# A change to a kernel

A Trainium2 kernel in raw Bass. Each change is traced through the code before it is run; then its result is given, and at the end why.

## The inputs

From the reference program:

~~~python
kernel_name = 'mk_gnn_resnorm_d2_gnn_r8_8e4340'
~~~

The reference program's inputs, by name, type and shape:

~~~text
x: float32 [6250, 256]
src: int32 [106250]
dst: int32 [106250]
edge_attr_256: float32 [106250, 256]
L0_gnn_W1: float32 [256, 256]
L0_gnn_b1: float32 [256]
L0_gnn_W2: float32 [256, 256]
L0_gnn_b2: float32 [256]
L0_gnn_bn1_gamma: float32 [256]
L0_gnn_bn1_beta: float32 [256]
L0_gnn_bn1_mean: float32 [256]
L0_gnn_bn1_var: float32 [256]
L0_gnn_bn2_gamma: float32 [256]
L0_gnn_bn2_beta: float32 [256]
L0_gnn_bn2_mean: float32 [256]
L0_gnn_bn2_var: float32 [256]
L1_gnn_W1m: float32 [256, 256]
L1_gnn_b1m: float32 [256]
L1_gnn_W2m: float32 [256, 256]
L1_gnn_b2m: float32 [256]
L1_gnn_W1u: float32 [256, 512]
L1_gnn_b1u: float32 [512]
L1_gnn_W2u: float32 [512, 256]
L1_gnn_b2u: float32 [256]
L1_gnn_gamma: float32 [256]
L1_gnn_beta: float32 [256]
~~~

## The kernel

This version passes the check below. Parts that the changes do not touch are left out, as marked.

~~~python
from contextlib import ExitStack
import numpy as np
import concourse.bass as bass
from concourse import mybir
ALU = mybir.AluOpType
ACT = mybir.ActivationFunctionType
AX_X = mybir.AxisListType.X
F32 = mybir.dt.float32
F32R = mybir.dt.float32r
I32 = mybir.dt.int32
P = 128
D = 256
KD = D // P
TILES = 8
PAIRS = TILES // 2
# ... lines 16 to 19 left out
ROUND = 16
PER_ROUND = ROUND // PAIRS
ERING = 8
AHEAD = 3
# ... lines 24 to 42 left out
def groups(eng, body, first, stop):
    for i in range(first):
        for q in range(PER_ROUND):
            body(i, q)
    with eng.Fori(0, stop - first) as r:
        for q in range(PER_ROUND):
            body(r + first, q)
def known(n):
    return isinstance(n, int)
def build(nc, x, xT, src, dst, edge, edgeT, w1T, w2T, w1m, w2mT, w1u, w2u, vt, vr, out):
# ... lines 53 to 55 left out
    G = -(-E // GROUP)
    T = G * TILES
    M = G * PAIRS
# ... lines 59 to 65 left out
    assert M == ROUND * C and G > full and KH == 2 * KD and G <= 512 and CHUNK % 2 == 0 and N % 2 == 0
    chunks = [(c * CHUNK, min(CHUNK, N - c * CHUNK)) for c in range(C)]
    need = [min(G, PER_ROUND * (c + 1) + 1) for c in range(C)]
# ... lines 69 to 81 left out
    def groups_needed(c):
        return need[c] if known(c) else PER_ROUND * c + PER_ROUND + 1
# ... lines 84 to 88 left out
    z_dram = nc.dram_tensor("z_scratch", [G, P, AHEAD * D], F32, kind="Internal").ap()
    with ExitStack() as ctx:
        def sb(name, shape, dt=F32):
            return ctx.enter_context(nc.sbuf_tensor(name, shape, dt))
        def sem(name):
            return ctx.enter_context(nc.semaphore(name))
        def sems(name, n):
            return [sem(f"{name}{i}") for i in range(n)]
        bank = [ctx.enter_context(nc.psum_tensor(f"bank{i}", [P, 512], F32)) for i in range(8)]
        acc = sb("acc", [P, KD + 1, NPAD])
        e_all = sb("e_all", [P, ERING, 2 * D])
        e_sb = [e_all[:, s, :].rearrange("p (t d) -> p t d", d=D) for s in range(ERING)]
        eT_sb = [e_all[:, s, 0:KD * (2 * P if s % PAIRS < 2 else P)].rearrange("p (k e) -> p k e", k=KD)
                 for s in range(ERING)]
        m_all = sb("m_all", [P, ROUND, 2, D + 4])
        m_sb = [m_all[:, s, :, 0:D] for s in range(ROUND)]
        with ExitStack() as first:
            def sb_first(name, shape):
                return first.enter_context(nc.sbuf_tensor(name, shape, F32))
            ez_sb = [sb_first(f"ez{s}", [P, KD, AHEAD * P]) for s in range(2)]
            zc_sb = [sb_first(f"zc{s}", [P, AHEAD * D]) for s in range(2)]
# ... lines 110 to 150 left out
        flat = node[:].rearrange("p i n -> p (i n)")
        dst_i = flat[:, 0:T].rearrange("p (g u) -> p g u", u=TILES).bitcast(I32)
        TB = -(-T // P)
        ends_f = [flat[:, (1 + i) * TB * P:(2 + i) * TB * P] for i in range(2)]
        ends_i = [e.bitcast(I32) for e in ends_f]
        w2mT_sb = node[:, 6, :].rearrange("p (k m) -> p k m", k=KD)
        w1u_sb = node[:, 7:9, :]
        b2u_row = node[0:1, 9, 0:D].rearrange("a (k p) -> a k p", k=KD)
        win_f, late = node[0:1, 10, 0:G], node[0:1, 10, 128:128 + G]
        assert 3 * TB * P <= 6 * 2 * D and G <= 128
        def vec(name, k):
            return vt_sb[:, VT.index(name), k:k + 1]
        def row(name, rows):
            i = len(VR) if name == "b2u" else VR.index(name)
            return vr_sb[0:rows, i, :].unsqueeze(1).broadcast_to([rows, BLK, D])
        dst_in, vt_in, consts_in, ends_in, lists_in = map(sem, ("dst_in", "vt_in", "consts_in", "ends_in", "lists_in"))
        src_first, src_rest = sem("src_first"), sem("src_rest")
        consts_made = sem("consts_made")
        tiny = sem("tiny")
        win_ready, win_spread, extent_ready, counted, general_made = map(
            sem, ("win_ready", "win_spread", "extent_ready", "counted", "general_made"))
        lists_float, lists_turned, lists_made, rows_spread = map(
            sem, ("lists_float", "lists_turned", "lists_made", "rows_spread"))
# ... lines 174 to 180 stand in the diff
        waited = sem("waited")
        gen_go, gen_added, gen_rel, gen_sel, gen_seg, gen_copied, gen_turned, gen_acc = map(
            sem, ("gen_go", "gen_added", "gen_rel", "gen_sel", "gen_seg", "gen_copied", "gen_turned", "gen_acc"))
        (xt_in, a_h, a_xc, a_f, a_z1, a_g, a_z2, a_t, a_u, a_uT, a_rs, a_x1, a_x1T, a_x1Ts, a_xab, a_y, a_yr, a_clear,
         a_dev, xab_out, y_out) = map(sem, (
            "xt_in", "a_h", "a_xc", "a_f", "a_z1", "a_g", "a_z2", "a_t", "a_u", "a_uT", "a_rs", "a_x1", "a_x1T",
            "a_x1Ts", "a_xab", "a_y", "a_yr", "a_clear", "a_dev", "xab_out", "y_out"))
        (xa_in, xb_in, b_q, b_v0, b_v, b_g0, b_g, b_w, b_r, b_s, b_nb, b_o, b_dev, o_out) = map(sem, (
            "xa_in", "xb_in", "b_q", "b_v0", "b_v", "b_g0", "b_g", "b_w", "b_r", "b_s", "b_nb", "b_o", "b_dev", "o_out"))
        block = ctx.enter_context(nc.Block())
        def first_edge(g):
            return E - GROUP if g >= full else g * GROUP
        def edge_rows(n):
            g, j = divmod(n, PAIRS)
            rows = edge[first_edge(g):first_edge(g) + GROUP, :].rearrange("(p u) d -> p u d", u=TILES)
            return rows[:, 2 * j:2 * j + 2, :]
        def edge_columns(g, first, last):
            e0 = first_edge(g)
            return edgeT[:, e0 + first * P:e0 + last * P].rearrange("(k p) e -> p k e", p=P)
        def ends(array, first, last):
            return array[first * GROUP:last * GROUP].rearrange("(g p u) -> p g u", p=P, u=TILES)
        def last_ends(array):
            return array[E - GROUP:E].rearrange("(p u) -> p u", u=TILES)
        def nodes_T(array, c):
            n0, w = chunks[c]
            return array.rearrange("(k p) n -> p k n", p=P)[:, :, n0:n0 + w]
        def node_rows(array, c):
            n0, w = chunks[c]
# ... lines 209 to 216 stand in the diff
            return 16 * (2 * i + s // ERING + 1)
        def e_used_again(i, s):
            each = 32 if s % PAIRS == 2 else 16
            return each * (2 * i) + each * (s // ERING + 1) + 16 * (M // ERING)
        def m_used(i):
            return 32 * i + 32
        def m_used_again(i):
            return 32 * i + 32 + 32 * (M // ROUND)
        def ez_used(i, q):
            return 32 * i + 16 * (q // 2 + 1)
        @block.sync
        def _(sp):
            sp.dma_start(src_p[:, 0:2, :], ends(src, 0, 2)).then_inc(src_first, 16)
            sp.dma_start(vt_sb[:], vt).then_inc(vt_in, 16)
            for n in range(ERING):
                sp.dma_start(e_sb[n], edge_rows(n)).then_inc(e_in[n], 16)
            sp.dma_start(w1m_sb[:], w1m.rearrange("(k p) m -> p k m", p=P)).then_inc(consts_in, 16)
            for g in range(2):
                sp.dma_start(ez_sb[g][:], edge_columns(g, TILES - AHEAD, TILES)).then_inc(ez_in[g], 16)
            for tile, array in ((w1T_sb, w1T), (w2T_sb, w2T), (w2mT_sb, w2mT), (w1u_sb, w1u), (w2u_sb, w2u)):
                sp.dma_start(tile[:], array.rearrange("(k p) m -> p k m", p=P)).then_inc(consts_in, 16)
            sp.dma_start(vr_sb[:, 0:len(VR), :], vr.partition_broadcast(P)).then_inc(consts_in, 16)
            sp.dma_start(b2u_row[:], vt[:, VT.index("b2u"):VT.index("b2u") + 1, :].rearrange("p a k -> a k p"),
                         allow_slow_non_contiguous=True).then_inc(consts_in, 16)
            sp.dma_start(src_p[:, 2:full, :], ends(src, 2, full)).then_inc(src_rest, 16)
            sp.dma_start(src_p[:, full, :], last_ends(src)).then_inc(src_rest, 16)
            def load_again(n):
                g, j = divmod(n, PAIRS)
                slot = n % ERING
                if j < 3:
                    sp.dma_start(eT_sb[slot], edge_columns(g, 2 * j, 2 * j + (2 if j < 2 else 1))).then_inc(e_in[slot], 16)
                if j == 2:
                    sp.wait_ge(z_out[g % 2], 16 * (g // 2 + 1))
                    sp.dma_start(e_all[:, slot, D:2 * D], z_dram[g, :, 0:D]).then_inc(e_in[slot], 16)
                if j == 3:
                    sp.dma_start(e_all[:, slot, :], z_dram[g, :, D:3 * D]).then_inc(e_in[slot], 16)
# ... lines 253 to 259 stand in the diff
                    sp.dma_start(ez_sb[(g + 1) % 2][:], edge_columns(g + 1, TILES - AHEAD, TILES)
                                 ).then_inc(ez_in[(g + 1) % 2], 16)
                if j == 3 and 1 <= g <= G:
                    sp.wait_ge(z_kept, g)
                    sp.dma_start(z_dram[g - 1], zc_sb[(g - 1) % 2][:]).then_inc(z_out[(g - 1) % 2], 16)
            def edges_second(n):
                g, j = divmod(n, PAIRS)
                if n + ERING < M:
                    if j < 3:
                        sp.wait_ge(z_made, 3 * g + j + 1)
                    if j >= 2:
                        sp.wait_ge(z_put, 2 * g + j - 1)
                    load_again(n + ERING)
            def node_a(i, s):
                if (c := due(A_AT, -10, i, s)) is not None:
                    if c:
                        sp.wait_ge(a_h, c)
                        sp.wait_ge(a_xc, c)
                    else:
                        sp.wait_ge(lists_made, 2)
                    sp.dma_start(xt_n[:, :, 0:chunks[c][1]], nodes_T(xT, c)).then_inc(xt_in, 16)
                if (c := due(A_AT, 18, i, s)) is not None:
                    rows = chunks[c][1] // 2
                    sp.wait_ge(a_xab, 2 * (c + 1))
                    sp.dma_start(node_rows(xa_dram, c), xa_n[0:rows, :, :]).then_inc(xab_out, 16)
                    sp.dma_start(node_rows(xb_dram, c), xb_n[0:rows, :, :]).then_inc(xab_out, 16)
                if (c := due(A_AT, 22, i, s)) is not None:
                    sp.wait_ge(a_yr, c + 1)
                    sp.dma_start(node_rows(y_dram, c), y_n[0:chunks[c][1] // 2, :, :]).then_inc(y_out, 16)
            def node_b(i, s):
                for offset, done, tile, array, loaded in ((0, b_r, xa_l, xa_dram, xa_in), (8, b_s, xb_l, xb_dram, xb_in)):
                    if (c := due(B_AT, offset, i, s)) is not None:
                        if c:
                            sp.wait_ge(done, c)
                        else:
                            sp.wait_ge(xab_out, 32 * C)
                        sp.dma_start(tile[0:chunks[c][1] // 2, :, :], node_rows(array, c)).then_inc(loaded, 16)
                if (c := due(B_AT, 35, i, s)) is not None:
# ... lines 298 to 304 stand in the diff
            is_general = sp.value_load(general[0:1, 0:1], min_val=0, max_val=1)
            with sp.If(is_general > 0):
                for n in range(PAIRS * (G + 1)):
                    edges_first(n)
                for n in range(A_END + 1):
                    node_a(*divmod(n, ROUND))
                prefill()
                for n in range(M):
                    edges_second(n)
                for n in range(B_END + 1):
                    node_b(*divmod(n, ROUND))
            with sp.Else():
                for n in range(A_END + 1):
                    edges_first(n)
                    node_a(*divmod(n, ROUND))
                prefill()
                for n in range(B_END + 1):
                    edges_second(n)
                    node_b(*divmod(n, ROUND))
            sp.wait_ge(o_out, 16 * C)
        @block.gpsimd
        def _(pool):
            def gather(table, sources, n):
                g, j = divmod(n, PAIRS)
                for t in range(2):
                    pool.indirect_dma_start(
                        out=m_sb[n % ROUND][:, t, :], out_offset=None, in_=table,
# ... lines 332 to 344 left out
            for n in range(2 * PAIRS, M):
# ... lines 346 to 348 left out
            pool.wait_ge(lists_made, 2)
            pool.wait_ge(pair_summed, M)
            pool.wait_ge(y_out, 16 * C)
            for n in range(M):
                if n >= ROUND:
                    pool.wait_ge(added, M + n - ROUND + 1)
                gather(y_dram, src_u, n)
        @block.scalar
        def _(act):
            whole = full * TILES
            blocks, left = divmod(whole, P)
            act.dma_start(win_i[:, 0:full], dst[0:full * GROUP].rearrange("(a g e) -> a g e", a=1, e=GROUP)[:, :, 0],
                          allow_slow_non_contiguous=True).then_inc(dst_in, 16)
            act.dma_start(win_i[:, full:G], dst[E - GROUP:E - GROUP + 1].rearrange("(a b) -> a b", a=1)
                          ).then_inc(dst_in, 16)
            act.dma_start(dst_i[:, full, :], last_ends(dst)).then_inc(dst_in, 16)
            act.dma_start(dst_i[:, 0:full, :], ends(dst, 0, full)).then_inc(dst_in, 16)
            for array, tile in ((src, ends_i[0]), (dst, ends_i[1])):
                act.dma_start(tile[:, 0:blocks * P].rearrange("t (b p) -> t b p", p=P),
                              array[0:blocks * P * P].rearrange("(b t p) -> t b p", t=P, p=P)).then_inc(lists_in, 16)
                act.dma_start(tile[0:left, blocks * P:(blocks + 1) * P],
                              array[blocks * P * P:whole * P].rearrange("(t p) -> t p", p=P)).then_inc(lists_in, 16)
                act.dma_start(tile[left:left + TILES, blocks * P:(blocks + 1) * P],
                              array[E - GROUP:E].rearrange("(t p) -> t p", p=P)).then_inc(lists_in, 16)
            act.wait_ge(acc_zero, 1)
            act.copy(acc[:], zero[:].unsqueeze(2).broadcast_to([P, KD + 1, NPAD])).then_inc(acc_zero, 1)
            act.wait_ge(w_fused, 1)
            for k in range(KD):
                act.copy(wmu_sb[:, k, :], bank[k][:]).then_inc(w_kept, 1)
            act.copy(bmu_hi[:], bank[6][0:1, :]).then_inc(w_kept, 1)
            act.wait_ge(bn_made, 1)
            act.wait_ge(general_made, 1)
            is_general = act.value_load(general[0:1, 0:1], min_val=0, max_val=1)
            def node_a(i, s):
                if (c := due(A_AT, 0, i, s)) is not None:
                    w = span(c)[1]
                    act.wait_ge(xt_in, 16 * c + 16)
                    if later(c):
                        act.wait_ge(a_u, c)
                    for k in range(KD):
                        last = act.activation(xc_n[:, k, 0:w], xt_n[:, k, 0:w], ACT.Identity, bias=bn_c[:, 1, k:k + 1])
                    last.then_inc(a_xc, 1)
                if (c := due(A_AT, 1, i, s)) is not None:
                    w = span(c)[1]
                    act.wait_ge(a_h, c + 1)
                    if later(c):
                        act.wait_ge(a_z1, c)
                    for k in range(KD):
                        last = act.activation(f_n[:, k, 0:w], h_n[:, k, 0:w], ACT.Identity,
                                              bias=bn_c[:, 0, k:k + 1], scale=bn_s[:, 0, k:k + 1])
                    last.then_inc(a_f, 1)
                if (c := due(A_AT, 4, i, s)) is not None:
                    w = span(c)[1]
                    act.wait_ge(a_z1, c + 1)
                    if later(c):
                        act.wait_ge(a_z2, c)
                    for k in range(KD):
                        last = act.activation(g_n[:, k, 0:w], node_bank(c, 0)[:, k * CHUNK:k * CHUNK + w], ACT.Gelu,
# ... lines 407 to 418 left out
                if (c := due(A_AT, 17, i, s)) is not None:
                    w = span(c)[1]
                    act.wait_ge(a_x1T, c + 1)
                    if later(c):
                        act.wait_ge(a_y, c)
                    act.copy(x1T_n[:, :, 0:w],
                             node_bank(c, 1)[:, 0:KD * CHUNK].rearrange("p (k n) -> p k n", n=CHUNK)[:, :, 0:w]
                             ).then_inc(a_x1Ts, 1)
            def node_b(i, s):
                for half, (offset, made, done) in enumerate(((4, b_v0, b_g0), (8, b_v, b_g))):
                    if (c := due(B_AT, offset, i, s)) is not None:
                        w = span(c)[1]
                        act.wait_ge(made, c + 1)
                        if later(c):
                            act.wait_ge(b_w, c)
                        for k in range(KD):
                            last = act.activation(g2_n[:, half, k, 0:w], bank[3][:, k * CHUNK:k * CHUNK + w],
                                                  ACT.Gelu, bias=vec(("b1u_lo", "b1u_hi")[half], k))
                        last.then_inc(done, 1)
                if (c := due(B_AT, 33, i, s)) is not None:
                    rows = span(c)[1] // 2
                    act.wait_ge(b_nb, c + 1)
                    if later(c):
                        act.wait_ge(o_out, 16 * c)
                    for b in range(BLK):
# ... lines 444 to 459 stand in the diff
                    act.wait_ge(taken, ROUND * i + s - ZBANKS + 1)
                lo = D if s % PAIRS == 2 else 0
                if lo:
                    act.wait_ge(z_made, 3 * (PER_ROUND * i + s // PAIRS) + 3)
                act.copy(z_bank(s)[:, lo:2 * D], e_all[:, s % ERING, lo:2 * D]).then_inc(z_put, 1)
            def gelu(i, s):
                act.wait_ge(added, M + ROUND * i + s + 1)
                if not (known(i) and ROUND * i + s < ZBANKS):
                    act.wait_ge(pair_summed, M + ROUND * i + s - ZBANKS + 1)
                act.activation(m_hi[s % ZBANKS][:], z_bank(s)[:], ACT.Gelu).then_inc(act_high, 1)
                act.activation(z_bank(s)[:], z_bank(s)[:], ACT.Gelu).then_inc(act_made, 1)
            def copy_sums(first, i, q):
                h = PER_ROUND * i + q
                act.wait_ge(pair_summed, first + PAIRS * h + PAIRS)
                if not (known(h) and first == 0 and h < 2):
                    act.wait_ge(sum_turned, first // PAIRS + h - 1)
                act.copy(sum_n[q % 2][:], bank[q % 2][0:WIN, 0:D + 1]).then_inc(sum_copied, 1)
# ... lines 477 to 489 stand in the diff
                if not known(i) or i * ROUND + s < M:
                    if j == 1:
                        put_z(i, s + 1, act_low)
                    gelu(i, s)
                    if j == 1:
                        put_z(i, s + 2, act_low)
                before = (i, q - 2) if q >= 2 else (i - 1, q - 2 + PER_ROUND)
                if j == 0 and (not known(i) or 0 <= PER_ROUND * before[0] + before[1] < G):
                    copy_sums(M, *before)
# ... lines 499 to 506 stand in the diff
                for j in range(PAIRS):
                    s = PAIRS * q + j
                    act.wait_ge(gen_added, ROUND * i + s + 1)
                    act.activation(m_sb[s], m_sb[s], ACT.Gelu).then_inc(act_made, 1)
            with act.If(is_general > 0):
                groups(act, relu_general, 1, C)
                rounds(act, node_a, *LOOP_A, A_END)
# ... lines 514 to 519 stand in the diff
        def _(pe):
            pe.wait_ge(win_ready, 1)
            pe.matmul(bank[7][:, 0:G], ones[0:1, :], win_f[:], start=True, stop=True).then_inc(win_spread, 1)
            pe.wait_ge(extent_ready, 1)
            pe.matmul(bank[6][:, 0:1], ones[:], extent[:, 2:3], start=True, stop=True).then_inc(counted, 1)
            pe.wait_ge(consts_made, 5)
            for i in range(2):
                pe.wait_ge(lists_float, i + 1)
                for b in range(TB):
                    tiles = min(P, T - b * P)
                    last = pe.transpose(bank[2 + 2 * i + b // 4][:, b % 4 * P:b % 4 * P + tiles],
                                        ends_f[i][0:tiles, b * P:(b + 1) * P], ident[0:tiles, 0:tiles])
                last.then_inc(lists_turned, 1)
            pe.wait_ge(consts_in, 16 * 8)
            pe.wait_ge(vt_in, 16)
            pe.wait_ge(general_made, 1)
            for i in range(KD):
                for k in range(KD):
                    pe.matmul(bank[i][:], w2mT_sb[:, k, i * P:(i + 1) * P], w1u_sb[:, k, :],
                              start=(k == 0), stop=(k == KD - 1))
            for k in range(KD):
                last = pe.matmul(bank[6][0:1, :], vec("b2m", k), w1u_sb[:, k, :], start=(k == 0), stop=(k == KD - 1))
            last.then_inc(w_fused, 1)
            pe.wait_ge(lists_made, 2)
            pe.matmul(bank[7][:, 0:D], ones[0:1, :], b2u_row[:].rearrange("a k p -> a (k p)"), start=True, stop=True
                      ).then_inc(rows_spread, 1)
            pe.wait_ge(w_kept, KD + 3)
            is_general = pe.value_load(general[0:1, 0:1], min_val=0, max_val=1)
            def dense(psum, weights, values, w):
                for i in range(KD):
                    for k in range(KD):
                        last = pe.matmul(psum[:, i * CHUNK:i * CHUNK + w], weights[:, k, i * P:(i + 1) * P],
                                         values[:, k, 0:w], start=(k == 0), stop=(k == KD - 1))
                return last
            def node_a(i, s):
# ... lines 555 to 561 stand in the diff
                if (c := due(A_AT, 5, i, s)) is not None:
                    pe.wait_ge(a_g, c + 1)
                    dense(node_bank(c, 0), w2T_sb, g_n, span(c)[1]).then_inc(a_z2, 1)
                if (c := due(A_AT, 9, i, s)) is not None:
                    rows = span(c)[1] // 2
                    pe.wait_ge(a_u, c + 1)
                    if later(c) and not (known(c) and c == C - 1):
                        pe.wait_ge(a_yr, c)
                    for b in range(BLK):
                        for k in range(KD):
                            last = pe.transpose(node_bank(c, 1)[0:rows, b * D + k * P:b * D + (k + 1) * P],
                                                u_n[:, k, b * rows:(b + 1) * rows], ident[:])
                    last.then_inc(a_uT, 1)
                if (c := due(A_AT, 15, i, s)) is not None:
                    rows = span(c)[1] // 2
                    pe.wait_ge(a_x1, c + 1)
                    for b in range(BLK):
                        for k in range(KD):
                            last = pe.transpose(node_bank(c, 1)[:, k * CHUNK + b * rows:k * CHUNK + (b + 1) * rows],
                                                x1_n[0:rows, b, k * P:(k + 1) * P], ident[0:rows, 0:rows])
                    last.then_inc(a_x1T, 1)
                if (c := due(A_AT, 18, i, s)) is not None:
                    rows = span(c)[1] // 2
# ... lines 585 to 590 left out
            def node_b(i, s):
                for half, (offset, made) in enumerate(((3, b_v0), (7, b_v))):
                    if (c := due(B_AT, offset, i, s)) is not None:
# ... lines 594 to 600 left out
                        for f in range(KD):
                            psum = bank[3][:, f * CHUNK:f * CHUNK + w]
# ... lines 603 to 608 left out
                for b in range(BLK):
                    if (c := due(B_AT, 11 + b, i, s)) is not None:
# ... lines 611 to 613 left out
                        for k in range(KH):
                            last = pe.matmul(bank[3][0:rows, b * D:(b + 1) * D],
# ... lines 616 to 620 left out
                for k in range(KD):
                    last = pe.matmul(psum[:, TURN + k * WIN:TURN + (k + 1) * WIN], sums[:, k * P:(k + 1) * P],
                                     ident[0:WIN, 0:WIN], start=True, stop=True, is_transpose=True, skip_group_check=True)
                if degrees:
                    last = pe.matmul(psum[:, TURN + KD * WIN:512], sums[:, D:D + 1].broadcast_to([WIN, P]),
                                     ident[0:WIN, 0:WIN], start=True, stop=True, skip_group_check=True)
                return last
            def tile_sums(psum, selection, slot, u):
                return pe.matmul(psum[:, 0:D + 1], selection[:, u, :].bitcast(F32), m_all[:, slot, u % 2, 0:D + 1],
                                 start=(u == 0), stop=(u == TILES - 1), skip_group_check=True)
            def sum_all_windows(h, q):
                pe.sem_inc(gen_go, 1)
                with pe.Fori(0, NW) as k:
                    n = h * NW + k
                    pe.wait_ge(gen_sel, n + 1)
                    pe.wait_ge(gen_acc, n + 1)
                    for u in range(TILES):
                        last = tile_sums(bank[0], sel[0], PAIRS * q + u // 2, u)
                    last.then_inc(gen_seg, 1)
                    pe.wait_ge(gen_copied, n + 1)
                    turn_sums(bank[0], sum_n[0], True).then_inc(gen_turned, 1)
                pe.wait_ge(gen_seg, (h + 1) * NW)
                pe.sem_inc(pair_summed, PAIRS)
# ... lines 644 to 657 stand in the diff
                pe.wait_ge(act_made, ROUND * i + s + 1)
                if j == 0:
                    pe.wait_ge(sel_made, g + 1)
                    if not (known(g) and g < 2):
                        pe.wait_ge(acc_done, g - 1)
                for u in (2 * j, 2 * j + 1):
                    last = tile_sums(bank[q % 2], sel[q % 2], s, u)
                last.then_inc(pair_summed, 1)
            def turn_group(first, i, q):
                h = first + PER_ROUND * i + q
                pe.wait_ge(sum_copied, h + 1)
                if first:
                    pe.wait_ge(acc_done, h)
                turn_sums(bank[2 if first else q % 2], sum_n[q % 2], first == 0).then_inc(sum_turned, 1)
            def product(i, s, taken):
                pe.wait_ge(e_in[s % ERING], e_used_again(i, s))
                if not (known(i) and ROUND * i + s < ZBANKS):
                    pe.wait_ge(taken, ROUND * i + s - ZBANKS + 1)
                for t in range(2 if s % PAIRS < 2 else 1):
                    for k in range(KD):
                        last = pe.matmul(z_bank(s)[:, t * D:(t + 1) * D], eT_sb[s % ERING][:, k, t * P:(t + 1) * P],
                                         w1m_sb[:, k, :], start=(k == 0), stop=(k == KD - 1))
                last.then_inc(z_made, 1)
            def sums_split(i, s):
                q, j = divmod(s, PAIRS)
                h = G + PER_ROUND * i + q
# ... lines 684 to 690 left out
                for t in range(2):
                    u = 2 * j + t
                    for part in (m_lo, m_hi):
                        last = pe.matmul(bank[q % 2][:, 0:D], sel[q % 2][:, u, :], part[s % ZBANKS][:, t * D:(t + 1) * D],
# ... lines 695 to 697 left out
            def first_pass(i, s):
                q, j = divmod(s, PAIRS)
                if not known(i) or i * ROUND + s < M:
# ... lines 701 to 703 left out
                before = (i, q - 1) if q else (i - 1, PER_ROUND - 1)
                if j == 1 and (not known(i) or 0 <= PER_ROUND * before[0] + before[1] < G):
                    turn_group(0, *before)
                node_a(i, s)
            def second_pass(i, s):
                q, j = divmod(s, PAIRS)
                if j < 3 and (not known(i) or i * ROUND + s < M):
                    product(i, s, act_low)
                earlier = (i, s - 4) if s >= 4 else (i - 1, s - 4 + ROUND)
                if not known(i) or 0 <= ROUND * earlier[0] + earlier[1] < M:
                    sums_split(*earlier)
                before = (i, 0) if q == 3 else (i - 1, q + 1)
                if j == 0 and (not known(i) or 0 <= PER_ROUND * before[0] + before[1] < G):
                    turn_group(G, *before)
                node_b(i, s)
            def sums_general(i, q):
                for a in range(AHEAD):
                    ahead(i, q, a)
                pe.wait_ge(act_made, ROUND * i + PAIRS * (q + 1))
                sum_all_windows(PER_ROUND * i + q, q)
            def products_general(i, q):
                for j in range(3):
                    product(i, PAIRS * q + j, gen_added)
                pe.wait_ge(act_made, M + ROUND * i + PAIRS * (q + 1))
                sum_all_windows(G + PER_ROUND * i + q, q)
            def banks_left():
                pe.wait_ge(a_t, C)
                pe.wait_ge(a_yr, C)
                pe.wait_ge(z_kept, G)
# ... lines 733 to 743 left out
        def _(dve):
# ... lines 745 to 754 left out
            def rsqrt_guess(y, v, t, variance):
                yield dve.tensor_scalar(v, variance, EPS, None, ALU.add)
                yield dve.tensor_scalar(t.bitcast(I32), v.bitcast(I32), 1, None, ALU.logical_shift_right)
                yield dve.tensor_scalar(y.bitcast(I32), t.bitcast(I32), -1.0, RSQRT_GUESS, ALU.mult, ALU.add)
            def newton(y, v, t):
                yield dve.tensor_tensor(t, y, y, ALU.mult)
                yield dve.scalar_tensor_tensor(out=t, in0=t, scalar=-0.5, in1=v, op0=ALU.mult, op1=ALU.mult)
                yield dve.scalar_tensor_tensor(out=y, in0=t, scalar=1.5, in1=y, op0=ALU.add, op1=ALU.mult)
# ... lines 763 to 788 left out
            dve.tensor_tensor(bn_c[:, 1, :], bn_t[:, 1, :], v["bn2_beta"], ALU.add).then_inc(bn_made, 1)
# ... lines 790 to 803 left out
            link(dve.tensor_copy(win_bc[:], bank[7][:, 0:G]))
# ... lines 805 to 814 left out
            dve.tensor_scalar(general[:], bank[6][:, 0:1], 1.0, None, ALU.min).then_inc(general_made, 1)
            if repeated:
                link(dve.tensor_tensor(rel_p[:, G - 1, :], rel_p[:, G - 1, :], repeat_p[:], ALU.add))
# ... lines 818 to 823 left out
            for i, to in enumerate((src_u, rel_u)):
                dve.wait_ge(lists_turned, i + 1)
                flat_to = to[:].rearrange("p g u -> p (g u)")
                dve.tensor_copy(flat_to[:, 0:4 * P], bank[2 + 2 * i][:])
                link(dve.tensor_copy(flat_to[:, 4 * P:T], bank[3 + 2 * i][:, 0:T - 4 * P]))
            link(from_window(rel_u))
            if repeated:
                link(dve.tensor_tensor(rel_u[:, G - 1, :], rel_u[:, G - 1, :], repeat_u[:], ALU.add))
            dve.sem_inc(lists_made, 2)
            dve.wait_ge(w_kept, KD + 1)
            dve.tensor_tensor(bmu_lo[:], bank[6][0:1, :], bmu_hi[:].bitcast(F32), ALU.subtract).then_inc(w_kept, 1)
            dve.wait_ge(rows_spread, 1)
            dve.tensor_copy(vr_sb[:, len(VR), :], bank[7][:, 0:D]).then_inc(w_kept, 1)
# ... lines 837 to 841 left out
            def selection(rel, first, i, q):
                h = first + PER_ROUND * i + q
                if not (known(h) and h < 2):
                    dve.wait_ge(pair_summed, PAIRS * h - PAIRS)
                g = PER_ROUND * i + q
                positions = rel[:, g, :] if known(g) else rel[:, bass.ds(g, 1), :].rearrange("p a u -> p (a u)")
                select(q % 2, positions.unsqueeze(2)).then_inc(sel_made, 1)
            def accumulate(psum, w, rows, done):
                at_w = acc[:, 0:rows, bass.ds(w, WIN)]
                dve.tensor_tensor(at_w, at_w, psum[:, TURN:TURN + rows * WIN].rearrange("p (k n) -> p k n", n=WIN),
                                  ALU.add).then_inc(done, 1)
            def accumulate_group(first, i, q, rows):
                h = first + PER_ROUND * i + q
                g = PER_ROUND * i + q
                w = dve.value_load(win_i[0:1, g:g + 1] if known(g) else win_i[0:1, bass.ds(g, 1)], min_val=0, max_val=N - 1)
                dve.wait_ge(sum_turned, h + 1)
                if not (known(h) and h < 1):
                    dve.wait_ge(acc_done, h)
                accumulate(bank[2 if first else q % 2], w, rows, acc_done)
            def all_windows(rel, first, i, q, rows):
                g = PER_ROUND * i + q
                h = first + g
                if not (known(h) and h < 1):
                    dve.wait_ge(acc_done, h)
                dve.tensor_tensor(rel_k[:], rel[:, bass.ds(g, 1), :].rearrange("p a u -> p (a u)"),
                                  win_bc[:, bass.ds(g, 1)].broadcast_to([P, TILES]), ALU.add).then_inc(gen_rel, 1)
                with dve.Fori(0, NW) as k:
                    n = h * NW + k
                    dve.wait_ge(gen_rel, h * (NW + 1) + k + 1)
                    select(0, rel_k[:].unsqueeze(2)).then_inc(gen_sel, 1)
                    dve.wait_ge(gen_sel, n + 1)
                    dve.tensor_scalar(rel_k[:], rel_k[:], float(-WIN), None, ALU.add).then_inc(gen_rel, 1)
                    dve.wait_ge(gen_seg, n + 1)
                    dve.tensor_copy(sum_n[0][:], bank[0][0:WIN, 0:D + 1]).then_inc(gen_copied, 1)
                    dve.wait_ge(gen_turned, n + 1)
                    accumulate(bank[0], k * WIN, rows, gen_acc)
# ... lines 878 to 886 stand in the diff
                if j < 3:
                    dve.wait_ge(z_made, 3 * g + j + 1)
                if j >= 2:
                    dve.wait_ge(z_put, 2 * g + j - 1)
                dve.wait_ge(m_in[s], m_used_again(i))
                z = z_bank(s)[:].rearrange("p (t d) -> p t d", d=D)
                dve.tensor_tensor(z if in_place else m_sb[s], z, m_sb[s], ALU.add).then_inc(done, 1)
            def low_part(i, s):
                dve.wait_ge(act_high, ROUND * i + s + 1)
                dve.wait_ge(act_made, M + ROUND * i + s + 1)
                dve.tensor_tensor(m_lo[s % ZBANKS][:], z_bank(s)[:], m_hi[s % ZBANKS][:].bitcast(F32), ALU.subtract
                                  ).then_inc(act_low, 1)
            def statistics(values, rows, at=0):
                for b in range(BLK):
                    last = dve.bn_stats(st_n[0:rows, b, :], values(b))
                yield last
                apart()
                for b in range(BLK):
                    last = dve.bn_aggr(mv_n[0:rows, at + b, :], st_n[0:rows, b, :])
                yield last
            def deviation(rows, first, at=slice(0, BLK)):
                y, v, t = rs_n[0:rows, at], ve_n[0:rows, at], nt_n[0:rows, at]
                if first:
# ... lines 910 to 917 left out
            def node_a(i, s):
                if (c := due(A_AT, 0, i, s)) is not None:
# ... lines 920 to 925 left out
                    dve.scalar_tensor_tensor(out=h_n[:, :, 0:w], in0=xt_n[:, :, 0:w], scalar=2.0,
                                             in1=acc[:, 0:KD, nodes(c)], op0=ALU.mult, op1=ALU.add).then_inc(a_h, 1)
# ... lines 928 to 942 left out
                if (c := due(A_AT, 7, i, s)) is not None:
# ... lines 944 to 946 left out
                    dve.tensor_tensor(h_n[:, :, 0:w],
                                      node_bank(c, 0)[:, 0:KD * CHUNK].rearrange("p (k n) -> p k n", n=CHUNK)[:, :, 0:w],
                                      h_n[:, :, 0:w], ALU.add).then_inc(a_t, 1)
                if (c := due(A_AT, 8, i, s)) is not None:
# ... lines 951 to 953 left out
                    for k in range(KD):
                        last = dve.scalar_tensor_tensor(out=u_n[:, k, 0:w], in0=h_n[:, k, 0:w], scalar=bn_s[:, 1, k:k + 1],
                                                        in1=xc_n[:, k, 0:w], op0=ALU.mult, op1=ALU.add)
# ... lines 957 to 971 left out
                for to, name, offset in ((xa_n, "b2u", 15), (xb_n, "beta", 16)):
                    if (c := due(A_AT, offset, i, s)) is not None:
# ... lines 974 to 977 left out
                        dve.tensor_tensor(to[0:rows, :, :], x1_n[0:rows, :, :], row(name, rows), ALU.add).then_inc(a_xab, 1)
                if (c := due(A_AT, 20, i, s)) is not None:
# ... lines 980 to 983 left out
                    dve.tensor_tensor(y_n[0:rows, :, :], node_bank(c, 1)[0:rows, :].rearrange("p (b d) -> p b d", d=D),
                                      row("b1m", rows), ALU.add).then_inc(a_yr, 1)
            def node_b(i, s):
# ... lines 987 to 995 left out
                if (c := due(B_AT, 13, i, s)) is not None:
# ... lines 997 to 1001 left out
                    dve.tensor_tensor(r_n[0:rows, :, :], bank[3][0:rows, :].rearrange("p (b d) -> p b d", d=D),
                                      xa_l[0:rows, :, :], ALU.add).then_inc(b_r, 1)
# ... lines 1004 to 1025 left out
                if (c := due(B_AT, 21, i, s)) is not None:
# ... lines 1027 to 1030 left out
                    for b in range(BLK):
                        last = dve.scalar_tensor_tensor(out=s_n[0:rows, b, :], in0=r_n[0:rows, b, :],
                                                        scalar=rs_n[0:rows, b:b + 1], in1=xb_l[0:rows, b, :],
                                                        op0=ALU.mult, op1=ALU.add)
# ... lines 1035 to 1044 left out
            def second_pass_general(i, q):
# ... lines 1046 to 1048 left out
                dve.sem_inc(added, PAIRS)
            def first_pass(i, s):
                q, j = divmod(s, PAIRS)
                if not known(i) or i * ROUND + s < M:
                    add_edges(i, s)
                before = (i, q - 1) if q else (i - 1, PER_ROUND - 1)
                if j == 3 and (not known(i) or 0 <= PER_ROUND * before[0] + before[1] < G):
                    accumulate_group(0, *before, KD + 1)
                after = (i, q + 1) if q + 1 < PER_ROUND else (i + 1, 0)
                if j == 2 and (not known(i) or PER_ROUND * after[0] + after[1] < G):
                    selection(rel_p, 0, *after)
                node_a(i, s)
            def second_pass(i, s):
                q, j = divmod(s, PAIRS)
                if not known(i) or i * ROUND + s < M:
                    add_rows(i, s, True, added)
                earlier = (i, s - 1) if s else (i - 1, ROUND - 1)
                if not known(i) or 0 <= ROUND * earlier[0] + earlier[1] < M:
                    low_part(*earlier)
                if j == 0 and (not known(i) or PER_ROUND * i + q < G):
                    selection(rel_u, G, i, q)
                before = (i, 0) if q == 3 else (i - 1, q + 1)
                if j == 1 and (not known(i) or 0 <= PER_ROUND * before[0] + before[1] < G):
                    accumulate_group(G, *before, KD)
# ... lines 1073 to 1114 left out
~~~

## The check

Each version is built for the chip and then run in the instruction-level simulator with its race detector on. The run must end, and the outputs must be finite and agree with the reference within bounds. A version can fail by a data race, a semaphore race, a deadlock, NaN or inf, wrong values, a read of memory that it has not written, or a refusal by the build. The simulator fills memory that was never written with NaN and refuses most reads of bytes that still belong to an earlier tile.

## Change 1, to the kernel above

~~~diff
--- before.py
+++ after.py
@@ -174,7 +174,8 @@
         bn_made, acc_zero, w_fused, w_kept = map(sem, ("bn_made", "acc_zero", "w_fused", "w_kept"))
         e_in, m_in = sems("e_in", ERING), sems("m_in", ROUND)
         ez_in, z_out = sems("ez_in", 2), sems("z_out", 2)
-        z_ahead, z_kept, z_put = map(sem, ("z_ahead", "z_kept", "z_put"))
+        z_ahead0, z_ahead, z_kept0, z_kept, z_put = map(sem, ("z_ahead0", "z_ahead", "z_kept0", "z_kept", "z_put"))
+        e_moved = sem("e_moved")
         added, act_made, act_high, act_low, z_made = map(sem, ("added", "act_made", "act_high", "act_low", "z_made"))
         sel_made, pair_summed, sum_copied, sum_turned, acc_done = map(
             sem, ("sel_made", "pair_summed", "sum_copied", "sum_turned", "acc_done"))
@@ -209,8 +210,9 @@
             return array[n0:n0 + w, :].rearrange("(b p) d -> p b d", b=BLK)
         def z_bank(s):
             return bank[4 + s % ZBANKS]
-        def ahead_bank(q):
-            return bank[4 + 2 * (q % 2):6 + 2 * (q % 2)]
+        def e_bank(s):
+            return bank[4 + s % 2]
+        ahead_bank = bank[6:8]
         def node_bank(c, i):
             return bank[(4 if known(c) and c == C - 1 else 2) + i]
         def e_used(i, s):
@@ -253,7 +255,7 @@
             def edges_first(n):
                 g, j = divmod(n, PAIRS)
                 if n + ERING < M:
-                    sp.wait_ge(added, n + 1)
+                    sp.wait_ge(e_moved, n + 1)
                     sp.dma_start(e_sb[n % ERING], edge_rows(n + ERING)).then_inc(e_in[n % ERING], 16)
                 if j == 0 and 1 <= g < G - 1:
                     sp.wait_ge(z_ahead, g)
@@ -298,7 +300,7 @@
                     sp.wait_ge(b_o, c + 1)
                     sp.dma_start(node_rows(out, c), o_n[0:chunks[c][1] // 2, :, :]).then_inc(o_out, 16)
             def prefill():
-                sp.wait_ge(added, M)
+                sp.wait_ge(e_moved, M)
                 for n in range(ERING):
                     load_again(n)
             sp.wait_ge(general_made, 1)
@@ -444,16 +446,22 @@
                         last = act.activation(o_n[0:rows, b, :], s_n[0:rows, b, :], ACT.Identity,
                                               bias=nb_n[0:rows, b:b + 1], scale=rs_n[0:rows, BLK + b:BLK + b + 1])
                     last.then_inc(b_o, 1)
+            def move_edges(i, s):
+                act.wait_ge(e_in[s % ERING], e_used(i, s))
+                if not (known(i) and ROUND * i + s < 2):
+                    act.wait_ge(added, ROUND * i + s - 1)
+                act.copy(e_bank(s)[:], e_all[:, s % ERING, :]).then_inc(e_moved, 1)
             def relu(i, s):
                 act.wait_ge(added, ROUND * i + s + 1)
                 act.activation(m_sb[s], m_sb[s], ACT.Relu).then_inc(act_made, 1)
-            def keep_z(i, q):
-                act.wait_ge(z_ahead, PER_ROUND * i + q + 1)
+            def keep_two(i, q):
+                act.wait_ge(z_ahead0, PER_ROUND * i + q + 1)
                 if not (known(i) and PER_ROUND * i + q < 2):
                     act.wait_ge(z_out[q % 2], 32 * i + 16 * (q // 2))
-                first, second = ahead_bank(q)
-                act.copy(zc_sb[q % 2][:, 0:2 * D], first[:])
-                act.copy(zc_sb[q % 2][:, 2 * D:3 * D], second[:, 0:D]).then_inc(z_kept, 1)
+                act.copy(zc_sb[q % 2][:, 0:2 * D], ahead_bank[0][:]).then_inc(z_kept0, 1)
+            def keep_third(i, q):
+                act.wait_ge(z_ahead, PER_ROUND * i + q + 1)
+                act.copy(zc_sb[q % 2][:, 2 * D:3 * D], ahead_bank[1][:, 0:D]).then_inc(z_kept, 1)
             def put_z(i, s, taken):
                 act.wait_ge(e_in[s % ERING], e_used_again(i, s))
                 if not (known(i) and ROUND * i + s < ZBANKS):
@@ -477,13 +485,17 @@
             def first_pass(i, s):
                 if not known(i) or i * ROUND + s < M:
                     relu(i, s)
+                after = (i, s + 2) if s + 2 < ROUND else (i + 1, s + 2 - ROUND)
+                if not known(i) or ROUND * after[0] + after[1] < M:
+                    move_edges(*after)
                 q, j = divmod(s, PAIRS)
+                if j == 3 and (not known(i) or PER_ROUND * i + q < G):
+                    keep_two(i, q)
                 before = (i, q - 1) if q else (i - 1, PER_ROUND - 1)
                 if not known(i) or 0 <= PER_ROUND * before[0] + before[1] < G:
                     if j == 0:
+                        keep_third(*before)
                         copy_sums(0, *before)
-                    if j == 2:
-                        keep_z(*before)
                 node_a(i, s)
             def second_pass(i, s):
                 q, j = divmod(s, PAIRS)
@@ -499,8 +511,10 @@
                 node_b(i, s)
             def relu_general(i, q):
                 for j in range(PAIRS):
+                    move_edges(i, PAIRS * q + j)
                     relu(i, PAIRS * q + j)
-                keep_z(i, q)
+                keep_two(i, q)
+                keep_third(i, q)
             def gelu_general(i, q):
                 for j in range(2, PAIRS):
                     put_z(i, PAIRS * q + j, gen_added)
@@ -514,6 +528,8 @@
                 groups(act, gelu_general, 1, C)
                 rounds(act, node_b, *LOOP_B, B_END)
             with act.Else():
+                move_edges(0, 0)
+                move_edges(0, 1)
                 rounds(act, first_pass, *LOOP_A, A_END)
                 rounds(act, second_pass, *LOOP_B, B_END)
         @block.tensor
@@ -555,7 +571,7 @@
                 if (c := due(A_AT, 2, i, s)) is not None:
                     pe.wait_ge(a_f, c + 1)
                     if known(c) and c == C - 1:
-                        pe.wait_ge(z_kept, G)
+                        pe.wait_ge(added, M)
                     elif later(c):
                         pe.wait_ge(a_t, c)
                     dense(node_bank(c, 0), w1T_sb, f_n, span(c)[1]).then_inc(a_z1, 1)
@@ -644,14 +660,14 @@
             def ahead(i, q, a):
                 if a == 0:
                     pe.wait_ge(ez_in[q % 2], ez_used(i, q))
-                    if not (known(i) and PER_ROUND * i + q < 2):
-                        pe.wait_ge(z_kept, PER_ROUND * i + q - 1)
+                if a != 1 and not (known(i) and PER_ROUND * i + q < 1):
+                    pe.wait_ge(z_kept if a else z_kept0, PER_ROUND * i + q)
                 for k in range(KD):
-                    last = pe.matmul(ahead_bank(q)[a // 2][:, a % 2 * D:(a % 2 + 1) * D],
+                    last = pe.matmul(ahead_bank[a // 2][:, a % 2 * D:(a % 2 + 1) * D],
                                      ez_sb[q % 2][:, k, a * P:(a + 1) * P],
                                      w1m_sb[:, k, :], start=(k == 0), stop=(k == KD - 1))
-                if a == AHEAD - 1:
-                    last.then_inc(z_ahead, 1)
+                if a:
+                    last.then_inc(z_ahead if a == AHEAD - 1 else z_ahead0, 1)
             def sums(i, s):
                 q, j = divmod(s, PAIRS)
                 g = PER_ROUND * i + q
@@ -878,9 +894,10 @@
                 dve.wait_ge(gen_acc, (h + 1) * NW + 1)
                 dve.sem_inc(acc_done, 1)
             def add_edges(i, s):
-                dve.wait_ge(e_in[s % ERING], e_used(i, s))
+                dve.wait_ge(e_moved, ROUND * i + s + 1)
                 dve.wait_ge(m_in[s], m_used(i))
-                dve.tensor_tensor(m_sb[s], m_sb[s], e_sb[s % ERING], ALU.add).then_inc(added, 1)
+                dve.tensor_tensor(m_sb[s], e_bank(s)[:].rearrange("p (t d) -> p t d", d=D), m_sb[s], ALU.add
+                                  ).then_inc(added, 1)
             def add_rows(i, s, in_place, done):
                 q, j = divmod(s, PAIRS)
                 g = PER_ROUND * i + q
~~~

### Trace

1. Hunks in order.
- Semaphores: `z_ahead0`, `z_kept0` and `e_moved` are new.
- Banks: `e_bank(s)` is `bank[4 + s % 2]`; `ahead_bank` becomes the fixed pair `bank[6:8]`, replacing a choice by group parity.
- SP `edges_first` and `prefill`: reuse of an `e_all` slot waits on `e_moved` instead of `added`.
- ACT: `move_edges` copies an `e_all` slot into PSUM bank 4 or 5; `keep_z` splits into `keep_two` (bank 6) and `keep_third` (half of bank 7).
- ACT `first_pass` moves two pairs ahead; `relu_general` moves then relus; the Else branch opens with `move_edges(0, 0)` and `move_edges(0, 1)`.
- PE `node_a`: the last chunk waits `added` M instead of `z_kept` G.
- PE `ahead`: waits and increments are split per bank.
- DVE `add_edges`: waits `e_moved` and reads `e_bank(s)` plus `m_sb[s]`.

2. Operands of the new instructions. ACT `act.copy(e_bank(s)[:], e_all[:, s % ERING, :])` writes [128, 512] fp32, 2048 bytes, exactly one bank. ScalarE may write 4-byte dtypes to PSUM. DVE `add_edges` has one PSUM input and one SBUF input; the Trainium skill's PSUM page allows at most one PSUM tensor input. Legal. No new SBUF is taken.

3. Do the move and the add block each other? Pair n moves after `added >= n - 1`, that is, after pair n-2 was added, which is the last reader of the same bank. For n = 0 and 1 there is no such wait. ACT trip s = 0: `relu` waits `added` 1; DVE waits `e_moved` 1, given by the prologue. Then `move_edges(0, 2)` waits `added` 1 and refills bank 4, which pair 0 has left. Middle trip n = 20 (i = 1, s = 4): `relu` waits `added` 21, then pair 22 moves after `added` 21. Last: pair M-1 moves in trip M-3. The chain advances, with no cycle. In the general path the move of pair n precedes `relu` of n, and DVE follows it.

4. SP reloading: `edges_first(n)` waits `e_moved` n+1, then loads pair n+8 into slot n%8. The only reader of that slot is now the ACT copy, whose increment fires on completion. `prefill` waits `e_moved` M. Both hold, and `e_in` counts are unchanged because `move_edges` uses `e_used(i, s)` as the DVE wait did.

5. Ahead banks. Group g: a = 0 and a = 1 write bank 6 after `z_kept0 >= g`, a = 2 writes bank 7 after `z_kept >= g`. Group 0 is exempt. Group 1 needs `z_kept0` 1, which `keep_two` of group 0 gives at ACT j = 3, needing `z_ahead0` 1 from a = 1 of group 0. `keep_third` of group 0 comes at j = 0 of group 1. The calls of `ahead` in PE's `first_pass` stand in lines 701 to 703, left out; their positions cannot be checked, only that the counts agree. `z_ahead` still counts one per group, so SP's reload of `ez_sb` after `z_ahead` g still follows all three products, PE finishing matmuls in order.

6. `zc_sb[q % 2]`: `keep_two` of group 2 waits `z_out[0] >= 16`, the store of group 0, which SP issues at j = 3 of g = 1 after `z_kept` 1. ACT gives that at trip 4, long before trip 11. `z_kept` rides on the later ACT copy, and ACT is FIFO. The store sees both parts.

7. Last node chunk. `node_bank(C-1, ·)` is banks 4 and 5, the move banks. PE waits `added` M, so every DVE read of them has ended, and every ACT write precedes its read. Chunk C-1 needs all G groups, so M adds do not depend on it. The second pass takes banks 4 to 7: `banks_left` waits `a_t` C, `a_yr` C and `z_kept` G. ACT's `put_z(0, 3)` into bank 7 stands behind the wait for `z_made` 3 in `put_z(0, 2)`, and PE raises that count only after its wait for `z_kept` G, so it is ordered behind ACT's own `keep_third`. Closed.

8. Start of the first pass: who used banks 4 and 5 before `move_edges(0, 0)`? The setup did. PE transposes the second list into `bank[2 + 2 * i + b // 4]`, that is, banks 4 and 5 for i = 1, and increments `lists_turned`. DVE then waits `lists_turned` 2 and runs `dve.tensor_copy(flat_to[:, 0:4 * P], bank[2 + 2 * i][:])` from bank 4 and a second copy from bank 5. Only afterwards does it run `dve.sem_inc(lists_made, 2)`.

9. Is ACT's first write ordered behind those DVE reads? The ACT waits before the branch are `acc_zero` 1, `w_fused` 1, `bn_made` 1, `general_made` 1, and then in `move_edges(0, 0)` `e_in[0] >= 16`.
- `w_fused` comes from PE after its transposes and the fused products. PE waits `general_made` there but nothing that DVE does after the transposes, so this orders PE's writes of banks 4 and 5, not DVE's reads.
- `bn_made` is incremented at line 789 and `general_made` at line 815, both before the list copies in DVE's program.
- `e_in[0]` is a DMA that SP issues at the very beginning.
- `added` is skipped for pairs 0 and 1.
None of them stands behind the DVE copies. ACT waits for `lists_made` nowhere before this.

10. Could something else give that order? PE waits `lists_made` 2 before `rows_spread` and `w_kept` KD+3, which protects its own first-pass writes. ACT has already left `w_fused` by then, and its own `w_kept` increments are not waits. Before the change ACT's first PSUM write came only in the second pass. Nothing is left out between line 348 and the first `node_a` in the ACT program, so the gap is on the page.

11. What follows. ACT's copy into bank 4 and DVE's read of bank 4 are a write and a read on different engines over the same bytes with no semaphore path between them; the same holds for bank 5 and `move_edges(0, 1)`. The Trainium skill's PSUM page says that two engines on one bank and quadrant at once raise a collision, and tells authors to semaphore-guard PSUM by bank and quadrant. If ACT came first, `rel_u` would hold edge features; even if timing puts DVE first, the pair stays unordered. In the general branch `relu_general` begins with `move_edges` as well, with the same gap.

12. Weighing. The steady state, slot reuse, ahead banks, last chunk and second pass all close. The first move into banks 4 and 5 does not: it lacks an order against DVE's reading of the turned `dst` list. The race is independent of the schedule for a detector that follows semaphores; wrong values would come only on some timings. The forecast is a data race on PSUM bank 4 at the start of the first pass.

Verdict before the run: it fails with a data race (chance of passing: 10 in 100).

### Result

The version failed with a data race.

~~~text
PsumBankConflict: PSUM bank conflict (core 0): Activation WRITE(bank4) and the earlier DVE READ(bank4) both use PSUM bank 4, partitions 0-31, and nothing orders them: the earlier instruction is DVE instruction #77 and engine Activation is only synchronized with DVE instructions through #74.
Prior Instruction I-16554 : DVE TensorCopy wait:S[lists_turned]>=2 out=[dt.float32@rel_u_set:[[832, 128], [1, 512]]] in=[dt.float32@bank4_set:[[512, 128], [1, 512]]] 
Current Instruction I-12032 : ACT TensorCopy wait:S[e_in0]>=16 out=[dt.float32@bank4_set:[[512, 128], [1, 512]]] in=[dt.float32@e_all_set:[[4096, 128], [1, 512]]]  update:S[e_moved]++1
~~~

## Trying a fix

Step 9 found this: Activation's WRITE of bank4, gated by S[e_in0]>=16, is unordered against DVE instruction #77, the `rel_u` list copy; synchronization reaches only #74. Waiting for `lists_made` 2 before the branch covers banks 4 and 5 in both paths.

~~~diff
--- before.py
+++ after.py
@@ -381,4 +381,5 @@
             act.wait_ge(bn_made, 1)
             act.wait_ge(general_made, 1)
+            act.wait_ge(lists_made, 2)
             is_general = act.value_load(general[0:1, 0:1], min_val=0, max_val=1)
             def node_a(i, s):
~~~

DVE raises `lists_made` after both list copies, before it waits for any `w_kept`, and ACT has already issued its own `w_kept` increments, so the wait closes no cycle. PE's transposes precede those copies and are covered too. No count or space changes. The remaining risk is a second fault in the first pass or the bank handovers, since the calls of `ahead` in PE's `first_pass` are left out. Chance of passing: 84 in 100.

The patched version passed the check.

The run confirms that `act.wait_ge(lists_made, 2)` removes the conflict and brings no deadlock in the branch that it took; the patched version was not run on a chip. It cures the fault with a real order. ACT's first two edge moves can no longer overlap the turning of the lists. The same wait directly before the first move in each branch would also serve; that was not tried.

## Why change 1 failed

The deciding rule comes from the message and the Trainium skill's PSUM page: two engines on one bank and quadrant need a semaphore path between them. Before the change the first pass wrote banks 4 and 5 from PE, in `ahead`, and PE's own `pe.wait_ge(lists_made, 2)` stood before that. The change handed the first write to ACT, which had no such wait.

On a chip (not run) an overlap raises `PSUM_COLLISION`, and an early ACT write would leave edge features in `rel_u`; whether the timing meets is not shown.

The trace in hindsight. The forecast was right, by the right cause: steps 8 and 9 decided it. Bank 5 with `move_edges(0, 1)` has the same gap, though the message names only bank 4.

Step 10 claims more than the page shows in "before the change ACT's first PSUM write came only in the second pass": the unchanged `node_a` at offset 4 has a Gelu activation whose input is `node_bank(c, 0)`, and the output lines printed show no PSUM, but lines 407 to 418 are left out, so the claim was not shown.

Step 5 rested on left-out calls of `ahead`. The patched version's pass bears out the closing of steps 3 to 7 for the simulator and the branch it took; the other branch rests on reading.

To carry over. When a change makes an engine write a PSUM bank that setup code used, look for a semaphore path, direct or through a third engine, from the last setup read or write of that bank by each other engine to the new write; a wait on an earlier increment of such an engine does not by itself order its later accesses.
